# A change to a kernel

A Trainium2 kernel in raw Bass. Each change is traced through the code before it is run; then its result is given, and at the end why.

## The inputs

From the reference program:

~~~python
kernel_name = 'mk_macaron_d1_jaxref_r8_e076c8'
~~~

The reference program's inputs, by name, type and shape:

~~~text
L0_attn_hidden_states: float32 [8, 256, 256]
L0_attn_Wq: float32 [256, 192]
L0_attn_Wk: float32 [256, 192]
L0_attn_Wv: float32 [256, 384]
L0_attn_Wa: float32 [256, 6]
L0_attn_Wb: float32 [256, 6]
L0_attn_Wg: float32 [256, 384]
L0_attn_Wo: float32 [384, 256]
L0_attn_conv_wq: float32 [192, 4]
L0_attn_conv_wk: float32 [192, 4]
L0_attn_conv_wv: float32 [384, 4]
L0_attn_A_log: float32 [6]
L0_attn_dt_bias: float32 [6]
L0_attn_norm_weight: float32 [64]
L0_ffn_gate_w: float32 [8, 256]
L0_ffn_w1: float32 [8, 256, 176]
L0_ffn_w2: float32 [8, 176, 256]
L0_ffn_w3: float32 [8, 256, 176]
L0_ffn_sw1: float32 [256, 176]
L0_ffn_sw2: float32 [176, 256]
L0_ffn_sw3: float32 [256, 176]
~~~

## The kernel

This version passes the check below. Parts that the changes do not touch are left out, as marked.

~~~python
from contextlib import ExitStack
import concourse.bass as bass
from concourse import mybir
ALU = mybir.AluOpType
ACT = mybir.ActivationFunctionType
AX_X = mybir.AxisListType.X
F32 = mybir.dt.float32
F32R = mybir.dt.float32r
BF16 = mybir.dt.bfloat16
I32 = mybir.dt.int32
P = 128
B, T, D = 8, 256, 256
CH = 32
# ... lines 14 to 16 left out
NT = NG * NC
KD = D // P
NP = NT // 2
TOK = NT * P
E, HID = 8, 176
NE = E + 1
UP = 2 * HID
HH = HID // 2
# ... lines 25 to 27 left out
H, DK, DV = 6, 32, 64
QK, VD = H * DK, H * DV
FEAT = 2 * QK + VD
FM = FEAT // P
GAB = VD + 2 * H
KO = VD // P
INST = NT * H
IH = INST // 32
SENT = (6, 3, 3)
assert sum(SENT) * 8 == INST
TAPS = 4
PAD = TAPS - 1
EARLY = 2
POOL_ROWS = 3
EPS = 1e-5
GTOK = NC * P
GX = 2 * GTOK // P + E - 1
NX = NG * GX
MAXT = GTOK // P
TOP = 2
XR, YR, GR = 4, 4, 8
XS = 3
ZW = GX * D // 4
FRONT = 12
JOBS = ([("sh", n) for n in range(FRONT)] + [("ex", x) for x in range(NX)]
        + [("sh", n) for n in range(FRONT, NT)])
NJ = len(JOBS)
# ... lines 55 to 61 stand in the diff
def of_kind(kind, q):
    return sum(k == kind for k, _ in JOBS[:q + 1])
def used(total, ring, r):
    return (total - r + ring - 1) // ring
def shared_at(n):
    return [i for kind, i in JOBS if kind == "sh"].index(n) + 1
C_ID, C_TRI, C_STR, C_BLK = 0, P, 2 * P, 3 * P
C_INC = 4 * P
C_NST = C_INC + CH
C_TIE = C_NST + CH
C_TWO = C_TIE + E * E
C_ONE = C_TWO + E
C_LT = C_ONE + E
C_UPTO = C_LT + P
C_FULL = C_UPTO + E * E
C_SLOT = C_FULL + MAXT
C_ALL = C_SLOT + GX + 1
def constants(np):
    c = np.zeros((P, C_ALL), np.float32)
    p = np.arange(P)
    same = p[:, None] // CH == p[None, :] // CH
    c[:, C_ID:C_ID + P] = np.eye(P)
# ... lines 84 to 98 left out
def macaron(nc, x, wq, wk, wv, wg, wa, wb, wo, cwq, cwk, cwv, a_log, dt_bias, nw, gate_w,
# ... lines 100 to 103 left out
    def at(name, off, shape, dt=F32):
        n = 4
        for s in shape[1:]:
            n *= s
        assert off + n <= room, (name, off + n, room)
        return nc.alloc_sbuf_tensor_at(name, shape, dt, offset=base + off)
# ... lines 110 to 112 left out
    xres = at("xres", 0, [P, NT, D])
    xhi = at("xhi", 16 * KB, [P, KD, TOK], F32R)
    xlo = at("xlo", 32 * KB, [P, KD, TOK], F32R)
    xres = at("xres", 0, [P, NT, D])
# ... lines 117 to 119 left out
    ident = at("ident", o, [P, C_ALL])
    o += 4 * C_ALL
    stats = at("stats", o, [P, NT, 6])
    o += 4 * NT * 6
    moments = at("moments", o, [P, NT, 2])
    o += 4 * NT * 2
    vareps = at("vareps", o, [P, NT])
    o += 4 * NT
    stdev = at("stdev", o, [P, NT])
    o += 4 * NT
    rstd = at("rstd", o, [P, NT])
    o += 4 * NT
    offset = at("offset", o, [P, NT])
    o += 4 * NT
    cw = at("cw", o, [P, FM, TAPS])
    o += 4 * FM * TAPS
    alog, dtb = at("alog", o, [P, H]), at("dtb", o + 32, [P, H])
    o += 64
    nwt = at("nwt", o, [P, 1])
    o += 32
    gr = at("gr", o, [P, KD, E])
# ... lines 141 to 146 stand in the diff
    FA = XN + 4 * 4 * D
    triu = ident[:, C_TRI:C_TRI + P]
    strict = ident[:, C_STR:C_STR + P]
    blocks = ident[:, C_BLK:C_BLK + P]
    incl = ident[:, C_INC:C_INC + CH]
    nstrict = ident[:, C_NST:C_NST + CH]
    tie = ident[:, C_TIE:C_TIE + E * E]
    upto = ident[:, C_UPTO:C_UPTO + E * E].rearrange("p (a b) -> p a b", a=E)
    W13B = 4 * NE * KD * UP
    W2B = 4 * NE * 2 * D
    ffn = []
    for f in range(2):
        t = {}
        t["w13h"] = at(f"w13h_{f}", F, [P, NE, KD, UP], F32R)
        t["w13l"] = at(f"w13l_{f}", F + W13B, [P, NE, KD, UP], F32R)
        t["w2h"] = at(f"w2h_{f}", F + 2 * W13B, [HH, NE, 2, D], F32R)
        t["w2l"] = at(f"w2l_{f}", F + 2 * W13B + W2B, [HH, NE, 2, D], F32R)
        t["r13"] = at(f"r13_{f}", F + W13B if f == 0 else 16 * KB, [P, NE, KD, UP])
        t["r2"] = at(f"r2_{f}", F + 2 * W13B + W2B, [HH, NE, 2, D])
# ... lines 166 to 171 stand in the diff
                                ("less", [P, NG, NC, E], F32), ("m01", [P, NG, NC, TOP, E], F32),
                                ("mt", [P, NG, NC, TOP, E], F32), ("s01", [P, NG, NC, TOP], F32),
                                ("den", [P, NG, NC], F32), ("rden", [P, NG, NC], F32),
                                ("full", [P, NG, E, MAXT], F32), ("tiles", [P, NG, E], F32),
                                ("run", [P, NG, E, E], F32), ("ends", [P, NG, E], F32),
                                ("starts", [P, NG, E], F32), ("posb", [P, NG, NC, E], F32),
                                ("own", [P, NG, GX, E], F32), ("owned", [P, NG, GX], F32),
                                ("owner", [P, NG, 32], I32), ("posi", [P, NG, NC * TOP], I32),
                                ("c01", [P, NG, NC, TOP], F32), ("chosen", [P, NG, NC + 1, E], BF16),
                                ("before_b", [P, P], BF16), ("ones_b", [P, P], BF16)):
            if name == "owner":
                r = (r + 63) // 64 * 64
            t[name] = at(f"{name}_{f}", r, shape, dt)
            n = 2 if dt == BF16 else 4
            for d in shape[1:]:
                n *= d
            if name == "xin" and f == 0:
                zero = at("zero", r, [P, ZW])
                assert 4 * ZW <= 4 * XR * D + 4 * XS * KD * P
            if name == "yg":
                assert n >= 4 * NG * NC * E * E
# ... lines 193 to 199 left out
    wo_r = at("wo_r", o, [P, KO, D])
    AEND = o + 4 * KO * D
# ... lines 202 to 206 left out
    woh = at("woh", o, [P, KO, D], F32R)
    wol = at("wol", o + 4 * KO * D, [P, KO, D], F32R)
    o += 8 * KO * D
# ... lines 210 to 213 left out
    wgabh = at("wgabh", o, [P, KD, GAB], F32R)
    wgabl = at("wgabl", o + 4 * KD * GAB, [P, KD, GAB], F32R)
    o += 8 * KD * GAB
    cb = at("cb", o, [P, 2, B, PAD + T])
    o += 8 * B * (PAD + T)
    YS = o
    ysum0 = at("ysum0", YS, [P, B, T])
    y = at("y", o + 4 * B * T, [P, NG, NC, NQ, CH])
    o += 8 * B * T
    assert o <= FEND, (o, FEND)
    SL = 4 * INST * CH
    assert 12 * KD * FEAT >= SL and 2 * SL <= 8 * KD * (FEAT + GAB) + 4 * B * (PAD + T)
    dec = at("dec", BR, [P, INST, CH])
    kT = at("kT", BR + SL, [P, NT, QK])
    qgT = at("qgT", BR + 2 * SL, [P, NT, QK])
    kb = at("kb", YS, [P, NT // 2, QK])
    tt = at("tt", BR + 3 * SL, [P, INST, CH])
    assert o >= BR + 4 * SL
    ab = at("ab", o, [P, NT, 2 * H])
    o += 4 * NT * 2 * H
# ... lines 234 to 242 stand in the diff
    SB = 4 * NG * VD
    dlt, tmpS, tmpR = (at(n, TL + i * SB, [P, NG, VD]) for i, n in enumerate(["dlt", "tmpS", "tmpR"]))
    osq = tmpR
    assert 4 * IH * 256 <= SB
    tmpU = at("tmpU", TL, [P, IH, 256])
    tmpP = at("tmpP", TL + SB, [P, IH, POOL_ROWS * CH])
    oh = at("oh", TL + 3 * SB, [P, NG, KO, P], F32R)
    ol = at("ol", TL + 4 * SB, [P, NG, KO, P], F32R)
    R = at("R", XN, [P, NG, VD])
    rhsd = at("rhsd", TL, [P, INST, CH])
    ltn = at("ltn", TL, [P, INST, CH])
    sqs = [at("sq0", XN, [P, NT // 2, P]), at("sq1", TL + 4 * TOK, [P, NT // 2, P])]
    ysums = [ysum0, at("ysum1", TL, [P, B, T])] * (FM // 2)
    ysums[FM - 1] = at("ysum5", 40 * KB, [P, B, T])
    o = TL + 5 * SB
    assert o >= TL + SL
    kq = at("kq", 16 * KB, [P, 2, NT, QK])
    X = at("X", 16 * KB, [P, IH, CH, CH])
    U = at("U", 16 * KB + SL, [P, IH, CH, CH])
    S = at("S", 42 * KB, [P, 2, NG, VD])
    ps = ctx.enter_context(nc.psum_tensor("ps", [P, 8, 512], F32))
    sorted_x = [nc.dram_tensor(f"sorted_x{g}", [GX * P, D], F32, kind="Internal").ap() for g in range(NG)]
    sorted_y = [nc.dram_tensor(f"sorted_y{g}", [GX * P, D], F32, kind="Internal").ap() for g in range(NG)]
    tri_out = nc.dram_tensor("tri_out", [NQ, INST, CH, CH], F32, kind="Internal").ap()
    inv_in = nc.dram_tensor("inv_in", [NQ, INST, CH, CH], F32, kind="Internal").ap()
    names = (
        "x_in0 x_in1 const_in rw_sh rw_sd rw_p0 rw_p1 rw_p2 rw_p3 rw_2 rgate rattn small_in x_out0 x_out1 tri_w tri_r inv_w inv_a inv_r "
# ... lines 270 to 276 stand in the diff
        "u_init row_ok inv_ok "
        "r_ok R_ok d_ok dlt_ok o_ok o_ev su_ok S_ok "
        "ost_ok osd_ok on_ok ot_ok oh_ok ol_ok wo_ok wo_ev").split()
    s = {n: sem(n) for n in names + [f"xin{r}" for r in range(XR)] + [f"yst{r}" for r in range(YR)]
         + [f"yg{r}" for r in range(GR)]}
    def gview(r):
        return r.rearrange("p (c b t) -> p c b t", c=TPC, b=NQ)
    def acc3(pe, dst, lh, ll, rh, rl, start, stop, **kw):
        pe.matmul(dst, ll, rh, start=start, stop=False, **kw)
        pe.matmul(dst, lh, rl, start=False, stop=False, **kw)
        return pe.matmul(dst, lh, rh, start=False, stop=stop, **kw)
    block = ctx.enter_context(nc.Block())
    def evicted(f, q):
        if JOBS[q][0] == "ex":
            return s["y_ok"], NX * f + of_kind("ex", q)
        return s["sh_ok"], NT * f + of_kind("sh", q)
    @block.sync
    def _(sp):
        def load_up(f, e0, e1, sm):
            t = ffn[f]
            for k in range(KD):
                r = slice(k * P, (k + 1) * P)
                for w, sw, c in ((w1, sw1, slice(0, HID)), (w3, sw3, slice(HID, UP))):
# ... lines 300 to 304 left out
        def load_shared_down(f, sm):
            for k in range(2):
                sp.dma_start(ffn[f]["r2"][:, E, k, :], sw2[k * HH:(k + 1) * HH, :]).then_inc(s[sm], 16)
        def load_down(f):
            for k in range(2):
                sp.dma_start(ffn[f]["r2"][:, 0:E, k, :],
                             w2[:, k * HH:(k + 1) * HH, :].rearrange("e p d -> p e d")).then_inc(s["rw_2"], 16)
# ... lines 312 to 315 left out
        def clear_sorted(g):
            sp.wait_ge(s["zero_ok"], 1)
            rows = sorted_x[g].rearrange("(p r) d -> p (r d)", p=P)
            for i in range(GX * D // ZW):
                sp.dma_start(rows[:, i * ZW:(i + 1) * ZW], zero[:, :]).then_inc(s[f"zeroed{g}"], 16)
        def sorted_tiles(f):
            def load(i):
# ... lines 323 to 327 left out
                if i >= XR:
                    sp.wait_ge(s["t1_ok"], NX * f + i - XR + 1)
                sp.dma_start(ffn[f]["xin"][:, i % XR, :],
                             sorted_x[g][j * P:(j + 1) * P, :]).then_inc(s[f"xin{i % XR}"], 16)
            def store(i):
                g, j = divmod(i, GX)
                sp.wait_ge(s["y_ok"], NX * f + i + 1)
# ... lines 335 to 341 left out
        sp.dma_start(ident[:, :], consts[:, :]).then_inc(s["const_in"], 16)
# ... lines 343 to 408 left out
        for n in range(0, NT, 2):
            g, c = divmod(n, NC)
            sp.wait_ge(s["cmb_ok"], NT + n + 2)
# ... lines 412 to 417 left out
    def _(pe):
        def layernorm(ph, g):
            if ph == 0 and g == 0:
                pe.wait_ge(s["const_in"], 16)
            for n in range(g * NC, (g + 1) * NC):
# ... lines 423 to 427 left out
                for k in range(KD):
                    mm = pe.transpose(ps[:, m % 4, k * 2 * P + (n % 2) * P:k * 2 * P + (n % 2) * P + P],
                                      xn[:, src, k * P:(k + 1) * P], ident[:, C_ID:C_ID + P])
                mm.then_inc(s["tr_ok"], 1)
        def scores(f, g):
            if g == 0:
                pe.wait_ge(s["wgt_lo"], 1)
            for c in range(NC):
# ... lines 436 to 439 left out
                for k in range(KD):
                    mm = acc3(pe, ps[:, 4 + g, 256 + c * E:256 + (c + 1) * E], xhi[:, k, tok], xlo[:, k, tok],
                              gh[:, k, :], gl[:, k, :], k == 0, k == KD - 1, skip_group_check=True)
            mm.then_inc(s["sc_ok"], 1)
        def positions(f, g):
# ... lines 445 to 451 left out
            for n in range(NC):
                later = NC - n
                mm = pe.matmul(ps[:, 4 + g, 320 + (n + 1) * E:320 + (NC + 1) * E].rearrange("p (n e) -> p n e", e=E),
                               t["ones_b"][:, :], chosen[:, g, n:n + 1, :].broadcast_to((P, later, E)),
                               start=False, stop=(n == NC - 1), skip_group_check=True)
            mm.then_inc(s["pos_ok"], 1)
        def feed_forward(f):
            t = ffn[f]
            expert = {}
            def turn_in(q):
                x_ = JOBS[q][1]
                pe.wait_ge(s[f"xin{x_ % XR}"], 16 * (used(NX, XR, x_ % XR) * f + x_ // XR + 1))
                if x_ >= 2:
                    pe.wait_ge(s["xl_ok"], NX * f + x_ - 1)
                for k in range(KD):
                    mm = pe.transpose(ps[:, 2 + x_ % 2, k * P:(k + 1) * P], t["xin"][:, x_ % XR, k * P:(k + 1) * P],
                                      ident[:, C_ID:C_ID + P])
                mm.then_inc(s["t1_ok"], 1)
            def up(q):
                kind, i = JOBS[q]
                if q == 0:
                    pe.wait_ge(s["wlo_sh"], 2 * f + 1)
                if q in FIRST[:1]:
                    pe.wait_ge(s["wlo_p"], LOWS * f + PP)
                    pe.wait_ge(s["wlo_v"], LOWV * f + PAIRS - PP)
                if q >= 2:
                    pe.wait_ge(s["a_ok"], NJ * f + q - 1)
                dst = ps[:, q % 2, 0:UP]
                if kind == "sh":
                    pe.wait_ge(s["xlo_ok"], NP * 2 * f + i // 2 + 1)
                    tok = slice(i * P, (i + 1) * P)
                    for k in range(KD):
                        mm = acc3(pe, dst, xhi[:, k, tok], xlo[:, k, tok], t["w13h"][:, E, k, :], t["w13l"][:, E, k, :],
                                  k == 0, k == KD - 1)
                else:
                    pe.wait_ge(s["xl_ok"], NX * f + i + 1)
                    e = bass.ds(expert[i], 1)
                    for k in range(KD):
                        mm = acc3(pe, dst, t["xh"][:, i % XS, k, :], t["xl"][:, i % XS, k, :],
                                  t["w13h"][:, e, k, :].rearrange("p o c -> p (o c)"),
# ... lines 492 to 503 stand in the diff
                if q == 0:
                    pe.wait_ge(s["wlo_sh"], 2 * f + 2)
# ... lines 506 to 511 stand in the diff
                dst = ps[:, 6 + q % 2, 0:D]
                for k in range(2):
                    if kind == "sh":
                        wh, wl = t["w2h"][:, E, k, :], t["w2l"][:, E, k, :]
                    else:
                        e = bass.ds(expert[i], 1)
                        wh = t["w2h"][:, e, k, :].rearrange("p o c -> p (o c)")
# ... lines 519 to 525 stand in the diff
                    if q == FIRST[g] - 1:
                        pe.wait_ge(s["owner_ok"], NG * f + g + 1)
                        _, regs = nc.values_load_multi_w_load_instructions(
                            t["owner"][0:1, g, 0:GX], engines=[pe.engine], min_val=0, max_val=E - 1,
                            skip_runtime_bounds_check_because="a count of experts, cut off at the last one on VectorE")
                        expert.update({g * GX + j: v for j, v in enumerate(regs)})
                if q < NJ:
# ... lines 533 to 542 stand in the diff
            job = [0]
            def bank():
                n = job[0]
                job[0] += 1
                if n >= 4:
                    pe.wait_ge(s["pj_ev"], n - 3)
                return n % 4
            def features(m):
                for ch in range(NCHUNK):
                    n = bank()
                    c = slice(ch * CHUNK, (ch + 1) * CHUNK)
                    f = slice(m * P, (m + 1) * P)
                    for k in range(KD):
                        mm = acc3(pe, ps[:, n, :], wqkvh[:, k, f], wqkvl[:, k, f], xhi[:, k, c], xlo[:, k, c],
                                  k == 0, k == KD - 1)
                    mm.then_inc(s["pj_ok"], 1)
            def gate_tiles(r):
                for i in range(4 * r, 4 * r + 4):
                    n = bank()
                    c = slice(i * P, (i + 1) * P)
                    for k in range(KD):
                        mm = acc3(pe, ps[:, n, 0:GAB], xhi[:, k, c], xlo[:, k, c], wgabh[:, k, :], wgabl[:, k, :],
                                  k == 0, k == KD - 1)
                    mm.then_inc(s["pj_ok"], 1)
            def turn(m):
                pe.wait_ge(s["conv_ok"], m + 1)
                for r in range(4):
                    if m > 0:
                        pe.wait_ge(s["tq_ev"], 4 * (m - 1) + r + 1)
                    for i in range(4):
                        g, c = divmod(4 * r + i, NC)
                        mm = pe.transpose(ps[:, 4 + r, i * P:(i + 1) * P],
                                          y[:, g, c, :, :].rearrange("p b t -> p (b t)"),
                                          ident[:, C_ID:C_ID + P])
                    mm.then_inc(s["tq_ok"], 1)
# ... lines 578 to 588 left out
        def decays():
            pe.wait_ge(s["pj_ev"], FM * NCHUNK + NT)
            pe.wait_ge(s["g_ok"], 1)
            gall = small["g"][:, :, :].rearrange("p n h -> p (n h)")
            for r, m in enumerate((triu, strict, blocks)):
                mm = pe.matmul(ps[:, 0, r * INST:(r + 1) * INST], m, gall, start=True, stop=True)
            mm.then_inc(s["cum_ok"], 1)
# ... lines 596 to 604 left out
        def grams(turn):
            pe.wait_ge(s["dec_ok"], INST * CH // 512)
            pe.wait_ge(s["ge_ok"], 1)
            for i in range(INST):
# ... lines 609 to 617 left out
                for q in range(NQ):
                    r = slice(CH * q, CH * q + CH)
                    mm = pe.matmul(ps[r, bank, (i % 8) * 2 * CH:(i % 8 + 1) * 2 * CH], kT[r, n, f], kq[r, :, n, f],
                                   start=True, stop=True)
                if i % 8 == 7:
                    mm.then_inc(s["gm_ok"], 1)
            turn(FM - 1)
        def chunk_steps():
# ... lines 626 to 636 left out
            def predict(c):
                pe.wait_ge(s["S_ok"], c)
                for g, h, r, v in each():
                    mm = pe.matmul(ps[r, g, v], kT[r, g * NC + c, h * DK:(h + 1) * DK], S[r, c % 2, g, v],
                                   start=True, stop=True)
                mm.then_inc(s["r_ok"], 1)
            def within(c):
                for g, h, r, v in each():
                    mm = pe.matmul(ps[r, 4 + g, v], dec[r, (g * NC + c) * H + h, :], dlt[r, g, v],
                                   start=(c == 0 and h == 0), stop=True, skip_group_check=True)
                mm.then_inc(s["o_ok"], 1)
            def turn(c):
                pe.wait_ge(s["on_ok"], c + 1)
                for g in range(NG):
                    if c > 0:
                        pe.wait_ge(s["wo_ev"], NG * (c - 1) + g + 1)
                    for k in range(KO):
                        mm = pe.transpose(ps[:, 6 + g, k * P:(k + 1) * P],
                                          qkv[:, g * NC + c, 2 * QK + k * P:2 * QK + (k + 1) * P],
                                          ident[:, C_ID:C_ID + P])
                    mm.then_inc(s["ot_ok"], 1)
            def deltas(c):
# ... lines 659 to 661 left out
                for g, h, r, v in each():
                    mm = pe.matmul(ps[r, 2 + g, v], tt[r, (g * NC + c) * H + h, :], R[r, g, v],
                                   start=True, stop=True)
                mm.then_inc(s["d_ok"], 1)
# ... lines 666 to 670 left out
            def update(c):
                for g, h, r, v in each():
                    mm = pe.matmul(ps[r, g, v], qkv[r, g * NC + c, QK + h * DK:QK + (h + 1) * DK],
                                   dlt[r, g, v], start=True, stop=True)
                mm.then_inc(s["su_ok"], 1)
            def project_out(c):
                for g in range(NG):
                    pe.wait_ge(s["ol_ok"], NG * c + g + 1)
                    for k in range(KO):
                        mm = acc3(pe, ps[:, 6 + g, 0:D], oh[:, g, k, :], ol[:, g, k, :],
                                  woh[:, k, :], wol[:, k, :], k == 0, k == KO - 1)
                    mm.then_inc(s["wo_ok"], 1)
# ... lines 683 to 715 left out
    def _(act):
        def layernorm(ph, g):
            if g == 0 and ph == 1:
                act.wait_ge(s["moe_ok"], 1)
# ... lines 720 to 737 left out
            for m in range(base // 2, base // 2 + NP // 2):
                act.wait_ge(s["tr_ok"], NT * ph + 2 * m + 2)
                act.copy(xhi[:, :, m * 2 * P:(m + 1) * 2 * P],
# ... lines 741 to 747 left out
        def high_shared_up(f):
            act.wait_ge(s["rw_sh"], 16 * 4 * (f + 1))
            act.copy(ffn[f]["w13h"][:, E, :, :], ffn[f]["r13"][:, E, :, :]).then_inc(s["whi_sh"], 1)
        def high_shared_down(f):
            act.wait_ge(s["rw_sd"], 16 * 2 * (f + 1))
            act.copy(ffn[f]["w2h"][:, E, :, :], ffn[f]["r2"][:, E, :, :]).then_inc(s["whi_sh"], 1)
        def high_pair(f, p):
            act.wait_ge(s[f"rw_p{p}"], 16 * 4 * (f + 1))
            es = slice(2 * p, 2 * p + 2)
            act.copy(ffn[f]["w13h"][:, es, :, :], ffn[f]["r13"][:, es, :, :]).then_inc(s["whi_p"], 1)
        def high_down(f):
            act.wait_ge(s["rw_2"], 32 * (f + 1))
            act.copy(ffn[f]["w2h"][:, 0:E, :, :], ffn[f]["r2"][:, 0:E, :, :]).then_inc(s["whi_2"], 1)
        def feed_forward(f):
            t = ffn[f]
            def silu(q):
                act.wait_ge(s["up_ok"], NJ * f + q + 1)
                if q >= 2:
                    act.wait_ge(s["a_ok"], NJ * f + q - 1)
                act.activation(t["sil"][:, q % 2, :], ps[:, q % 2, 0:HID], ACT.Silu).then_inc(s["silu_ok"], 1)
            def high_in(q):
                i = JOBS[q][1]
                act.wait_ge(s["t1_ok"], NX * f + i + 1)
                if i >= XS:
                    act.wait_ge(s["up_ok"], NJ * f + EXJ[i - XS] + 1)
# ... lines 773 to 778 stand in the diff
                act.copy(t["ah"][:, q % 2, :, :],
                         ps[0:HH, 4 + q % 2, 0:D].rearrange("p (k t) -> p k t", k=2)).then_inc(s["ah_ok"], 1)
            def result(q):
                i = JOBS[q][1]
                act.wait_ge(s["dn_ok"], NJ * f + q + 1)
                uses = used(NX, YR, i % YR) * f + i // YR
# ... lines 785 to 799 stand in the diff
                act.wait_ge(s["cmb_ok"], NT + n + 2)
                for q in range(1, NQ, 2):
                    act.dma_start(out[g * NQ + q, c * CH:(c + 2) * CH].rearrange("(c t) d -> t c d", t=CH),
                                  xres[CH * q:CH * q + CH, n:n + 2, :]).then_inc(s["x_out1"], 16)
        def project():
            act.wait_ge(s["rattn"], 16 * 13)
            act.wait_ge(s["moe_ok"], 1)
            act.copy(wqkvh[:, :, :], wqkv_r[:, :, :]).then_inc(s["attn_hi"], 1)
            act.copy(wgabh[:, :, :], wgab_r[:, :, :]).then_inc(s["attn_hi"], 1)
        def convolve():
            act.wait_ge(s["wo_sc"], 1)
            act.copy(woh[:, :, :], wo_r[:, :, :]).then_inc(s["wo_sc"], 1)
            act.wait_ge(s["small_in"], 16 * 11)
            act.wait_ge(s["cbz"], 1)
            def silu_turned(m):
                for r in range(4):
                    act.wait_ge(s["tq_ok"], 4 * m + r + 1)
                    act.activation(qkv[:, 4 * r:4 * r + 4, m * P:(m + 1) * P],
                                   ps[:, 4 + r, :].rearrange("p (n f) -> p n f", n=4),
                                   ACT.Silu).then_inc(s["tq_ev"], 1)
            job = [0]
            def features(m):
                for ch in range(NCHUNK):
# ... lines 823 to 829 left out
                    act.copy(cb[:, m % 2, g * NQ:(g + 1) * NQ, t0:t0 + TPC * CH].rearrange(
# ... lines 831 to 837 left out
            def gate_tiles(r):
                for i in range(4 * r, 4 * r + 4):
# ... lines 840 to 843 left out
                    act.copy(ab[:, i, :], ps[:, n % 4, VD:GAB]).then_inc(s["pj_ev"], 1)
# ... lines 845 to 852 left out
            def decay_and_beta():
                act.wait_ge(s["z_ok"], 1)
                act.activation(small["ez"][:, :, :], small["az"][:, :, :], ACT.Exp, scale=-1.0).then_inc(s["ez_ok"], 1)
                act.activation(small["eb"][:, :, :], ab[:, :, H:2 * H], ACT.Exp, scale=-1.0).then_inc(s["ez_ok"], 1)
                act.activation(alog[:, :], alog[:, :], ACT.Exp).then_inc(s["ez_ok"], 1)
                act.wait_ge(s["w_ok"], 1)
                act.activation(small["lnw"][:, :, :], small["w"][:, :, :], ACT.Ln).then_inc(s["lnw_ok"], 1)
# ... lines 860 to 883 left out
        def chunk_steps():
            flat = "p n h -> p (n h)"
            def outputs(c):
                act.wait_ge(s["o_ok"], c + 1)
                act.wait_ge(s["R_ok"], c + 1)
                for g in range(NG):
                    e = act.copy(qkv[:, g * NC + c, 2 * QK:FEAT], ps[:, 4 + g, 0:VD])
                e.then_inc(s["o_ev"], 1)
            def high(c):
                for g in range(NG):
                    act.wait_ge(s["ot_ok"], NG * c + g + 1)
                    if c > 0:
                        act.wait_ge(s["wo_ok"], NG * (c - 1) + g + 1)
                    act.copy(oh[:, g, :, :].rearrange("p k t -> p (k t)"),
                             ps[:, 6 + g, 0:KO * P]).then_inc(s["oh_ok"], 1)
            def deltas(c):
                act.wait_ge(s["d_ok"], c + 1)
                act.copy(dlt[:, :, :], ps[:, 2:4, 0:VD]).then_inc(s["dlt_ok"], 1)
            def deviation(c):
                cs = slice(c * NG * H, (c + 1) * NG * H)
                act.wait_ge(s["ost_ok"], c + 1)
                act.activation(small["ostd"][:, :, :].rearrange(flat)[:, cs],
                               small["orms"][:, :, :].rearrange(flat)[:, cs], ACT.Sqrt).then_inc(s["osd_ok"], 1)
            for c in range(NC + 2):
                if 0 < c <= NC:
                    outputs(c - 1)
                if c >= 2:
                    high(c - 2)
                if c < NC:
                    deltas(c)
                if 0 < c <= NC:
# ... lines 915 to 920 stand in the diff
        sigmoid(0, 0)
        high_pair(0, 0)
        high_pair(0, 1)
        high_pair(0, 2)
        layernorm(0, 1)
        sigmoid(0, 1)
        high_pair(0, 3)
        high_down(0)
        feed_forward(0)
        project()
        layernorm(1, 0)
        layernorm(1, 1)
        convolve()
        chunk_steps()
        act.wait_ge(s["ot_ok"], NT)
        act.wait_ge(s["on_ok"], NC)
        high_shared_up(1)
        for p in range(PAIRS):
            high_pair(1, p)
        act.wait_ge(s["wo_ev"], NT)
        high_shared_down(1)
# ... lines 942 to 949 left out
    def _(pool):
        def constants_for_positions(f):
# ... lines 952 to 954 left out
            pool.tensor_copy(t["before_b"][:, :], ident[:, C_LT:C_LT + P]).then_inc(s["init_ok"], 1)
        def low_shared(f):
            t = ffn[f]
            for i, (w, r) in enumerate((("w13", "r13"), ("w2", "r2"))):
                pool.wait_ge(s["whi_sh"], 2 * f + i + 1)
                pool.tensor_tensor(t[w + "l"][:, E, :, :], t[r][:, E, :, :], t[w + "h"][:, E, :, :].bitcast(F32),
                                   ALU.subtract).then_inc(s["wlo_sh"], 1)
        def low_pair(f, p):
            t = ffn[f]
            pool.wait_ge(s["whi_p"], PAIRS * f + p + 1)
            for e in (2 * p, 2 * p + 1):
                ins = pool.tensor_tensor(t["w13l"][:, e, :, :], t["r13"][:, e, :, :], t["w13h"][:, e, :, :].bitcast(F32),
                                         ALU.subtract)
# ... lines 968 to 977 left out
        def gather(f, g):
# ... lines 979 to 981 left out
            for n in range(NC):
                for k in range(TOP):
                    slot = (g * NC + n) * TOP + k
                    if slot >= GR:
                        pool.wait_ge(s["cmb_ok"], NT * f + (slot - GR) // TOP + 1)
# ... lines 987 to 990 left out
        def attention():
            pool.wait_ge(s["moe_ok"], 1)
            pool.memset(cb[:, :, :, 0:PAD], 0.0).then_inc(s["cbz"], 1)
            pool.wait_ge(s["attn_hi"], 2)
            pool.tensor_tensor(wqkvl[:, :, :], wqkv_r[:, :, :], wqkvh[:, :, :].bitcast(F32),
                               ALU.subtract).then_inc(s["attn_lo"], 1)
            pool.tensor_tensor(wgabl[:, :, :], wgab_r[:, :, :], wgabh[:, :, :].bitcast(F32),
                               ALU.subtract).then_inc(s["attn_lo"], 1)
            pool.wait_ge(s["wo_sc"], 2)
            pool.tensor_tensor(wol[:, :, :], wo_r[:, :, :], woh[:, :, :].bitcast(F32),
                               ALU.subtract).then_inc(s["wo_sc"], 1)
# ... lines 1002 to 1004 left out
            gall = small["g"][:, :, :].rearrange("p n h -> p (n h)")
# ... lines 1006 to 1037 left out
            pool.tensor_tensor(vv, vv, small["beta"][:, :, :].unsqueeze(3).broadcast_to((P, NT, H, DV)),
# ... lines 1039 to 1059 left out
        pool.wait_ge(s["const_in"], 16)
        constants_for_positions(0)
        pool.wait_ge(s["wgt_hi"], 1)
        pool.tensor_tensor(gl[:, :, :], gr[:, :, :], gh[:, :, :].bitcast(F32), ALU.subtract).then_inc(s["wgt_lo"], 1)
# ... lines 1064 to 1082 left out
    def _(v):
# ... lines 1084 to 1101 left out
        def layernorm(ph, g):
# ... lines 1103 to 1107 left out
            def normal(n):
                if ph == 1 and n >= 4:
                    v.wait_ge(s["tr_ok"], NT * ph + n - 3)
                v.tensor_scalar(xn[:, n % 4 if ph == 1 else n, :], xres[:, n, :], moments[:, n, 0:1], rstd[:, n:n + 1],
                                ALU.subtract, ALU.mult).then_inc(s["xn_even"], 1)
# ... lines 1113 to 1115 left out
            for m in range(base // 2, base // 2 + NP // 2):
# ... lines 1117 to 1120 left out
                v.tensor_tensor(xlo[:, :, c], ps[:, m % 4, :].rearrange("p (k t) -> p k t", k=KD),
                                xhi[:, :, c].bitcast(F32), ALU.subtract).then_inc(s["xlo_ok"], 1)
        def low_pair(f, p):
# ... lines 1124 to 1126 left out
            v.tensor_tensor(t["w13l"][:, es, :, :], t["r13"][:, es, :, :], t["w13h"][:, es, :, :].bitcast(F32),
                            ALU.subtract).then_inc(s["wlo_v"], 1)
        def low_down(f):
            t = ffn[f]
            v.wait_ge(s["whi_2"], f + 1)
            v.tensor_tensor(t["w2l"][:, 0:E, :, :], t["r2"][:, 0:E, :, :], t["w2h"][:, 0:E, :, :].bitcast(F32),
                            ALU.subtract).then_inc(s["wlo_v"], 1)
        def route(f, g):
# ... lines 1135 to 1138 left out
            pick = ident[:, C_TWO:C_TWO + E].unsqueeze(1).broadcast_to((P, NC, E))
            pick1 = ident[:, C_ONE:C_ONE + E].unsqueeze(1).broadcast_to((P, NC, E))
# ... lines 1141 to 1147 left out
            link(v.tensor_tensor(rank, rank, less, ALU.subtract))
# ... lines 1149 to 1151 left out
            link(v.tensor_tensor(m01[:, :, 1, :], mt[:, :, 0, :], m01[:, :, 0, :], ALU.subtract))
# ... lines 1153 to 1159 left out
                                        op0=ALU.mult, op1=ALU.mult))
            v.wait_ge(s["pos_ok"], NG * f + g + 1)
            rows = ps[:, 4 + g, 320:320 + NC * E].rearrange("p (n e) -> p n e", e=E)
            total = ps[:, 4 + g, 320 + NC * E:320 + (NC + 1) * E]
            link(v.tensor_tensor(t["full"][:, g], total.unsqueeze(2).broadcast_to((P, E, MAXT)),
                                 ident[:, C_FULL:C_FULL + MAXT].unsqueeze(1).broadcast_to((P, E, MAXT)), ALU.is_gt))
            link(v.tensor_reduce(t["tiles"][:, g], t["full"][:, g], AX_X, ALU.add))
            link(v.tensor_tensor(t["run"][:, g], upto, t["tiles"][:, g].unsqueeze(1).broadcast_to((P, E, E)), ALU.mult))
            link(v.tensor_reduce(t["ends"][:, g], t["run"][:, g], AX_X, ALU.add))
            link(v.tensor_tensor(t["starts"][:, g], t["ends"][:, g], t["tiles"][:, g], ALU.subtract))
            link(v.scalar_tensor_tensor(out=t["posb"][:, g], in0=t["starts"][:, g].unsqueeze(1).broadcast_to((P, NC, E)),
                                        scalar=float(P), in1=rows, op0=ALU.mult, op1=ALU.add))
            link(v.tensor_tensor(mt, m01, t["posb"][:, g].unsqueeze(2).broadcast_to((P, NC, TOP, E)), ALU.mult))
            link(v.tensor_reduce(t["s01"][:, g], mt, AX_X, ALU.add))
            v.tensor_copy(t["posi"][:, g, :], t["s01"][:, g].rearrange("p n k -> p (n k)")).then_inc(s["posi_ok"], 1)
            link(v.tensor_tensor(t["own"][:, g], ident[:, C_SLOT:C_SLOT + GX].unsqueeze(2).broadcast_to((P, GX, E)),
                                 t["ends"][:, g].unsqueeze(1).broadcast_to((P, GX, E)), ALU.is_gt))
            link(v.tensor_reduce(t["owned"][:, g], t["own"][:, g], AX_X, ALU.add))
            v.tensor_scalar(t["owner"][:, g, 0:GX], t["owned"][:, g], float(E - 1), None, ALU.min).then_inc(s["owner_ok"], 1)
        def feed_forward(f):
            t = ffn[f]
# ... lines 1181 to 1187 stand in the diff
                i = JOBS[q][1]
                v.wait_ge(s["xh_ok"], NX * f + i + 1)
                if i >= XS:
                    v.wait_ge(s["up_ok"], NJ * f + EXJ[i - XS] + 1)
# ... lines 1192 to 1202 stand in the diff
                v.scalar_tensor_tensor(out=xres[:, n, :], in0=ps[:, 6 + q % 2, 0:D], scalar=0.5, in1=xres[:, n, :],
                                       op0=ALU.mult, op1=ALU.add).then_inc(s["sh_ok"], 1)
            def combine(n):
                g, c = divmod(n, NC)
                v.wait_ge(s["sh_ok"], NT * f + shared_at(n))
                for k in range(TOP):
                    slot = (n * TOP + k) % GR
                    v.wait_ge(s[f"yg{slot}"], 16 * (used(NT * TOP, GR, slot) * f + n * TOP // GR + 1))
                    ins = v.scalar_tensor_tensor(out=xres[:, n, :], in0=t["yg"][:, slot, :], scalar=t["c01"][:, g, c, k:k + 1],
                                                 in1=xres[:, n, :], op0=ALU.mult, op1=ALU.add)
                    if k == 0:
                        link(ins)
                ins.then_inc(s["cmb_ok"], 1)
                if f == 0:
                    v.wait_ge(s["cmb_ok"], n + 1)
# ... lines 1218 to 1233 stand in the diff
                        combine(n)
            for n in range(NC, NT):
                combine(n)
            v.wait_ge(s["cmb_ok"], NT * (f + 1))
            v.sem_inc(s["moe_ok"], 1)
        def convolve():
            m_ = small
            def tap(m, i):
                link(v.scalar_tensor_tensor(out=ysums[m][:, :, :], in0=cb[:, m % 2, :, i:i + T],
                                            scalar=cw[:, m, i:i + 1], in1=ysums[m][:, :, :],
                                            op0=ALU.mult, op1=ALU.add))
            def taps(m):
                v.wait_ge(s["tap_ok"], m + 1)
                v.wait_ge(s["cbz"], 1)
                for i in range(1, PAD):
                    tap(m, i)
            def last_tap(m):
                if m > 0:
                    v.wait_ge(s["tq_ok"], 4 * m)
                for b in range(B):
# ... lines 1254 to 1267 left out
            def softplus_in():
# ... lines 1269 to 1273 left out
                v.scalar_tensor_tensor(out=m_["az"][:, :, :], in0=m_["z"][:, :, :], scalar=-1.0,
                                       in1=m_["z"][:, :, :], op0=ALU.mult, op1=ALU.max).then_inc(s["z_ok"], 1)
            def softplus_mid():
                v.wait_ge(s["ez_ok"], 3)
                link(v.tensor_scalar(m_["w"][:, :, :], m_["ez"][:, :, :], 1.0, None, ALU.add))
                v.tensor_scalar(m_["isone"][:, :, :], m_["w"][:, :, :], 1.0, None, ALU.is_equal).then_inc(s["w_ok"], 1)
                link(v.tensor_scalar(m_["eb"][:, :, :], m_["eb"][:, :, :], 1.0, None, ALU.add))
                v.reciprocal(m_["beta"][:, :, :], m_["eb"][:, :, :]).then_inc(s["beta_ok"], 1)
            def decay():
                v.wait_ge(s["lnw_ok"], 1)
                v.wait_ge(s["w_ok"], 1)
                v.tensor_tensor(m_["lnw"][:, :, :], m_["lnw"][:, :, :], m_["isone"][:, :, :], ALU.add)
                link(v.scalar_tensor_tensor(out=m_["w"][:, :, :], in0=m_["w"][:, :, :], scalar=-1.0,
                                            in1=m_["isone"][:, :, :], op0=ALU.add, op1=ALU.add))
                link(v.reciprocal(m_["w"][:, :, :], m_["w"][:, :, :]))
                link(v.tensor_tensor(m_["lnw"][:, :, :], m_["lnw"][:, :, :], m_["ez"][:, :, :], ALU.mult))
                link(v.tensor_tensor(m_["lnw"][:, :, :], m_["lnw"][:, :, :], m_["w"][:, :, :], ALU.mult))
                link(v.scalar_tensor_tensor(out=m_["sp"][:, :, :], in0=m_["z"][:, :, :], scalar=0.0,
                                            in1=m_["lnw"][:, :, :], op0=ALU.max, op1=ALU.add))
# ... lines 1293 to 1312 left out
            for r in range(2):
# ... lines 1314 to 1320 left out
                v.tensor_tensor(kb[:, :, :].rearrange("p n (h d) -> p n h d", h=H), k4,
                                small["beta"][:, half, :].unsqueeze(3).broadcast_to((P, NT // 2, H, DK)),
# ... lines 1323 to 1342 left out
        def from_start():
# ... lines 1344 to 1348 left out
            link(v.tensor_tensor(small["bG"][:, :, :], small["beta"][:, :, :], G4, ALU.mult))
# ... lines 1350 to 1366 left out
        def chunk_steps():
# ... lines 1368 to 1370 left out
            def residues(c):
# ... lines 1372 to 1376 left out
                bg = small["bG"][:, c:NT:NC, :].unsqueeze(3).broadcast_to((P, NG, H, DV))
                link(v.tensor_tensor(tmpR[:, :, :].rearrange(heads, h=H),
                                     ps[:, 0:2, 0:VD].rearrange(heads, h=H), bg, ALU.mult))
                v.tensor_tensor(R[:, :, :], vb, tmpR[:, :, :], ALU.subtract).then_inc(s["R_ok"], 1)
# ... lines 1381 to 1385 left out
            def low(c):
                for g in range(NG):
                    v.wait_ge(s["oh_ok"], NG * c + g + 1)
                    v.tensor_tensor(ol[:, g, :, :].rearrange("p k t -> p (k t)"), ps[:, 6 + g, 0:KO * P],
                                    oh[:, g, :, :].rearrange("p k t -> p (k t)").bitcast(F32),
                                    ALU.subtract).then_inc(s["ol_ok"], 1)
            def mean_square(c):
                cs = slice(c * NG * H, (c + 1) * NG * H)
                ov = qkv[:, c:NT:NC, 2 * QK:FEAT]
                rms = small["orms"][:, :, :].rearrange(flat)[:, cs]
# ... lines 1396 to 1406 left out
            def normalize(c):
                ov = qkv[:, c:NT:NC, 2 * QK:FEAT]
                ov4 = ov.rearrange(heads, h=H)
                std = small["ostd"][:, :, :].rearrange(flat)[:, c * NG * H:(c + 1) * NG * H]
# ... lines 1411 to 1415 left out
            def residual(c):
                for g in range(NG):
                    n = g * NC + c
                    v.wait_ge(s["wo_ok"], NG * c + g + 1)
                    v.tensor_tensor(xres[:, n, :], xres[:, n, :], ps[:, 6 + g, 0:D], ALU.add).then_inc(s["wo_ev"], 1)
# ... lines 1421 to 1473 left out
def kernel(**inputs):
# ... lines 1475 to 1491 left out
    args.append(nc.dram_tensor("out_0_dram", (B, T, D), _mybir.dt.float32, kind="ExternalOutput").ap())
# ... lines 1493 to 1495 left out
~~~

## The check

Each version is built for the chip and then run in the instruction-level simulator with its race detector on. The run must end, and the outputs must be finite and agree with the reference within bounds. A version can fail by a data race, a semaphore race, a deadlock, NaN or inf, wrong values, a read of memory that it has not written, or a refusal by the build. The simulator fills memory that was never written with NaN and refuses most reads of bytes that still belong to an earlier tile.

## Change 1, to the kernel above

~~~diff
--- before.py
+++ after.py
@@ -55,7 +55,7 @@
 EXJ = [q for q, (kind, _) in enumerate(JOBS) if kind == "ex"]
 FIRST = [EXJ[g * GX] for g in range(NG)]
 LAST = [EXJ[g * GX + GX - 1] for g in range(NG)]
-POS1 = 4
+POS1 = 2
 PAIRS = E // 2
 PP = 3
 LOWS, LOWV = PP, PAIRS - PP + 1
@@ -141,6 +141,8 @@
     gh = at("gh", o + 4 * KD * E, [P, KD, E], F32R)
     gl = at("gl", o + 8 * KD * E, [P, KD, E], F32R)
     o += 12 * KD * E
+    ident_r = at("ident_r", o, [P, P], F32R)
+    o += 4 * P
     XN = (o + 63) // 64 * 64
     xn = at("xn", XN, [P, NT, D])
     F = XN + 4 * NT * D
@@ -166,6 +168,7 @@
         r = F + 2 * W13B + 2 * W2B
         for name, shape, dt in (("xin", [P, XR, D], F32), ("xh", [P, XS, KD, P], F32R), ("xl", [P, XS, KD, P], F32R),
                                 ("sil", [P, 2, HID], F32), ("a", [P, 2, HID], F32),
+                                ("th", [P, 2, HID], F32R), ("tl", [P, 2, HID], F32R),
                                 ("ah", [HH, 2, 2, P], F32R), ("al", [HH, 2, 2, P], F32R),
                                 ("ysb", [P, YR, D], F32), ("yg", [P, GR, D], F32),
                                 ("sc", [P, NG, NC, E], F32), ("rank", [P, NG, NC, E], F32),
@@ -234,9 +237,11 @@
     ss_qk = at("ss_qk", o, [P, NT, 2 * H])
     o += 4 * NT * 2 * H
     small = {}
-    for n in ["z", "az", "ez", "w", "lnw", "isone", "sp", "g", "eb", "beta", "bG", "orms", "ostd"]:
+    for n in ["z", "az", "ez", "w", "lnw", "isone", "sp", "g", "eb", "beta"]:
         small[n] = at("sm_" + n, o, [P, NT, H])
         o += 4 * NT * H
+    for n, dead in (("bG", 5), ("orms", 3), ("ostd", 2)):
+        small[n] = at("sm_" + n, o - 4 * NT * H * dead, [P, NT, H])
     ge = at("ge", o, [P, 3, INST])
     o += 12 * INST
     TL = o
@@ -270,7 +275,7 @@
         "init_ok zero_ok zeroed0 zeroed1 whi_sh whi_p whi_2 wlo_sh wlo_p wlo_v wgt_hi wgt_lo attn_hi attn_lo wo_sc "
         "st_ok ln_var ln_sd offset_ok xn_even xn_odd tr_ok xhi_ok xlo_ok "
         "sc_ok sig_ok chosen_ok pos_ok posi_ok owner_ok disp0 disp1 "
-        "t1_ok xh_ok xl_ok up_ok silu_ok a_ok t2_ok ah_ok al_ok dn_ok y_ok sh_ok cmb_ok moe_ok "
+        "t1_ok xh_ok xl_ok up_ok silu_ok a_ok idr_ok th_ok tl_ok t2_ok ah_ok al_ok dn_ok y_ok sh_ok cmb_ok moe_ok "
         "cbz pj_ok pj_ev tap_ok conv_ok tq_ok tq_ev dch "
         "sq_ok l2_ss l2_sd unit_ok q_unit z_ok ez_ok w_ok lnw_ok g_ok beta_ok "
         "cum_ok ge_ok rhsd_ok dec_ok kb_ok qk_ok kT_ok qT_ok mask_ok gm_ok gm_ev scaled_ok kE_ok "
@@ -492,12 +497,16 @@
                                   t["w13l"][:, e, k, :].rearrange("p o c -> p (o c)"), k == 0, k == KD - 1)
                 mm.then_inc(s["up_ok"], 1)
             def turn_hidden(q):
-                pe.wait_ge(s["a_ok"], NJ * f + q + 1)
+                if q == 0:
+                    pe.wait_ge(s["idr_ok"], 1)
+                pe.wait_ge(s["tl_ok"], NJ * f + q + 1)
                 if q >= 2:
+                    pe.wait_ge(s["ah_ok"], NJ * f + q - 1)
                     pe.wait_ge(s["al_ok"], NJ * f + q - 1)
-                for k in range(2):
-                    mm = pe.transpose(ps[0:HH, 4 + q % 2, k * P:(k + 1) * P], t["a"][:, q % 2, k * HH:(k + 1) * HH],
-                                      ident[:, C_ID:C_ID + P])
+                for i, part in enumerate(("th", "tl")):
+                    for k in range(2):
+                        mm = pe.matmul(ps[0:HH, 4 + q % 2, (2 * i + k) * P:(2 * i + k + 1) * P],
+                                       t[part][:, q % 2, k * HH:(k + 1) * HH], ident_r[:, :], start=True, stop=True)
                 mm.then_inc(s["t2_ok"], 1)
             def down(q):
                 kind, i = JOBS[q]
@@ -506,6 +515,7 @@
                 if q in FIRST[:1]:
                     pe.wait_ge(s["wlo_p"], LOWS * f + LOWS)
                     pe.wait_ge(s["wlo_v"], LOWV * f + LOWV)
+                pe.wait_ge(s["ah_ok"], NJ * f + q + 1)
                 pe.wait_ge(s["al_ok"], NJ * f + q + 1)
                 if q >= 2:
                     pe.wait_ge(*evicted(f, q - 2))
@@ -519,7 +529,7 @@
                         wl = t["w2l"][:, e, k, :].rearrange("p o c -> p (o c)")
                     mm = acc3(pe, dst, t["ah"][:, q % 2, k, :], t["al"][:, q % 2, k, :], wh, wl, k == 0, k == 1)
                 mm.then_inc(s["dn_ok"], 1)
-            for q in range(NJ + 2):
+            for q in range(NJ + 3):
                 if q == POS1:
                     positions(f, 1)
                 for g in range(NG):
@@ -533,10 +543,10 @@
                     up(q)
                 if q + 2 < NJ and JOBS[q + 2][0] == "ex":
                     turn_in(q + 2)
-                if 1 <= q <= NJ:
-                    turn_hidden(q - 1)
-                if q >= 2:
-                    down(q - 2)
+                if 2 <= q <= NJ + 1:
+                    turn_hidden(q - 2)
+                if q >= 3:
+                    down(q - 3)
         def project():
             pe.wait_ge(s["xlo_ok"], 2 * NP)
             pe.wait_ge(s["attn_lo"], 2)
@@ -773,6 +783,11 @@
                 act.copy(t["xh"][:, i % XS, :, :],
                          ps[:, 2 + i % 2, 0:D].rearrange("p (k t) -> p k t", k=KD)).then_inc(s["xh_ok"], 1)
             def high_hidden(q):
+                act.wait_ge(s["a_ok"], NJ * f + q + 1)
+                if q >= 2:
+                    act.wait_ge(s["t2_ok"], NJ * f + q - 1)
+                act.copy(t["th"][:, q % 2, :], t["a"][:, q % 2, :]).then_inc(s["th_ok"], 1)
+            def high_turned(q):
                 act.wait_ge(s["t2_ok"], NJ * f + q + 1)
                 if q >= 2:
                     act.wait_ge(s["dn_ok"], NJ * f + q - 1)
@@ -785,15 +800,17 @@
                 if uses:
                     act.wait_ge(s[f"yst{i % YR}"], 16 * uses)
                 act.copy(t["ysb"][:, i % YR, :], ps[:, 6 + q % 2, 0:D]).then_inc(s["y_ok"], 1)
-            for q in range(NJ + 2):
+            for q in range(NJ + 3):
                 if q < NJ:
                     silu(q)
                 if q + 2 < NJ and JOBS[q + 2][0] == "ex":
                     high_in(q + 2)
                 if 1 <= q <= NJ:
                     high_hidden(q - 1)
-                if q >= 2 and JOBS[q - 2][0] == "ex":
-                    result(q - 2)
+                if 2 <= q <= NJ + 1:
+                    high_turned(q - 2)
+                if q >= 3 and JOBS[q - 3][0] == "ex":
+                    result(q - 3)
         def store_results():
             for n in range(0, NT, 2):
                 g, c = divmod(n, NC)
@@ -915,6 +932,8 @@
                     deviation(c - 1)
         act.wait_ge(s["rgate"], 32)
         act.copy(gh[:, :, :], gr[:, :, :]).then_inc(s["wgt_hi"], 1)
+        act.wait_ge(s["const_in"], 16)
+        act.copy(ident_r[:, :], ident[:, C_ID:C_ID + P]).then_inc(s["idr_ok"], 1)
         layernorm(0, 0)
         high_shared_up(0)
         high_shared_down(0)
@@ -1181,7 +1200,8 @@
             def product(q):
                 v.wait_ge(s["silu_ok"], NJ * f + q + 1)
                 if q >= 2:
-                    v.wait_ge(s["t2_ok"], NJ * f + q - 1)
+                    v.wait_ge(s["th_ok"], NJ * f + q - 1)
+                    v.wait_ge(s["tl_ok"], NJ * f + q - 1)
                 v.tensor_tensor(t["a"][:, q % 2, :], t["sil"][:, q % 2, :], ps[:, q % 2, HID:UP],
                                 ALU.mult).then_inc(s["a_ok"], 1)
             def low_in(q):
@@ -1192,11 +1212,17 @@
                 v.tensor_tensor(t["xl"][:, i % XS, :, :], ps[:, 2 + i % 2, 0:D].rearrange("p (k t) -> p k t", k=KD),
                                 t["xh"][:, i % XS, :, :].bitcast(F32), ALU.subtract).then_inc(s["xl_ok"], 1)
             def low_hidden(q):
+                v.wait_ge(s["th_ok"], NJ * f + q + 1)
+                if q >= 2:
+                    v.wait_ge(s["t2_ok"], NJ * f + q - 1)
+                v.tensor_tensor(t["tl"][:, q % 2, :], t["a"][:, q % 2, :], t["th"][:, q % 2, :].bitcast(F32),
+                                ALU.subtract).then_inc(s["tl_ok"], 1)
+            def low_turned(q):
                 v.wait_ge(s["ah_ok"], NJ * f + q + 1)
                 if q >= 2:
                     v.wait_ge(s["dn_ok"], NJ * f + q - 1)
-                v.tensor_tensor(t["al"][:, q % 2, :, :], ps[0:HH, 4 + q % 2, 0:D].rearrange("p (k t) -> p k t", k=2),
-                                t["ah"][:, q % 2, :, :].bitcast(F32), ALU.subtract).then_inc(s["al_ok"], 1)
+                v.tensor_copy(t["al"][:, q % 2, :, :],
+                              ps[0:HH, 4 + q % 2, D:2 * D].rearrange("p (k t) -> p k t", k=2)).then_inc(s["al_ok"], 1)
             def add_shared(q):
                 n = JOBS[q][1]
                 v.wait_ge(s["dn_ok"], NJ * f + q + 1)
@@ -1218,16 +1244,18 @@
                     e = v.bn_stats(stats[:, n, :], xres[:, n, :])
                     if c == NC - 1:
                         e.then_inc(s["st_ok"], 1)
-            for q in range(NJ + 2):
+            for q in range(NJ + 3):
                 if q < NJ:
                     product(q)
                 if q + 2 < NJ and JOBS[q + 2][0] == "ex":
                     low_in(q + 2)
                 if 1 <= q <= NJ:
                     low_hidden(q - 1)
-                if q >= 2 and JOBS[q - 2][0] == "sh":
-                    add_shared(q - 2)
-                if q == 2:
+                if 2 <= q <= NJ + 1:
+                    low_turned(q - 2)
+                if q >= 3 and JOBS[q - 3][0] == "sh":
+                    add_shared(q - 3)
+                if q == 1:
                     route(f, 1)
                 for n in range(NC):
                     if q == LAST[0] + 8 + 2 * n:
~~~

### Trace

1. The hunks in order:
 - `POS1` goes from 4 to 2.
 - `ident_r` is added, 512 bytes.
 - `th` and `tl` are added, [P,2,176] F32R, 1408 bytes each.
 - `bG`, `orms` and `ostd` move onto old slots of `small`.
 - Semaphores `idr_ok`, `th_ok` and `tl_ok` are new.
 - PE: `turn_hidden` becomes four F32R matmuls into banks 4/5, columns 0:512. `down` gains an `ah_ok` wait. The loop has NJ+3 trips, with turn lag 2 and down lag 3.
 - ACT: `high_hidden` now writes `th`, `high_turned` writes `ah`, and `result` has lag 3. `ident_r` is filled before `layernorm(0, 0)`.
 - DVE: `product` waits on `th_ok` and `tl_ok`. `low_hidden` writes `tl`, `low_turned` copies columns 256:512 to `al`, and `add_shared` has lag 3. `route(f, 1)` moves to q == 1.

2. Numbers. NG=2, NC=8, NT=16, E=8, GX=16+7=23, NX=46, NJ=62. Jobs 0..11 are shared, 12..57 expert, 58..61 shared. FIRST is 12 and 35; LAST[0] is 34.

3. Space. C_ALL is 880, so `ident` takes 3520 bytes. In the ffn part, `r` gains 512 bytes, then 2816 for `th`/`tl`. Taking 48 KiB as the start of the constants (that line is left out), F is near 70720, `r` near 158272, and the end near 199 KB. That end, of the ffn part alone, is more than 5 KiB below 208 KiB; the raw attention weights (`wo_r` among them) still lie behind it. The attention part gains 512 bytes and loses 3*384=1152, so its end falls by 640. `zero` needs 5888 bytes against 7168; its assert does not change.

4. Does the wider `turn_hidden` overwrite live routing data? `scores` uses bank 4+g, columns 256:320, and `positions` uses 320:392. The four matmuls cover 0:512, on quadrants 0-2. For bank 4, job 0 waits `tl_ok` 1. DVE issues that tl after `route(f,0)`, whose PSUM read of `rows` is linked. ACT's sigmoid reads precede its `th_ok`. For bank 5, job 1 is turned at q=3 and waits `tl_ok` 2. That is `low_hidden(1)` in DVE trip 2, after `route(f,1)` in trip 1. The move of route closes the overlap.

5. Does the moved route block? DVE trip 1 is `product(1)`, `low_hidden(0)`, then route, which waits `pos_ok` 2. PE reaches `positions(f,1)` at q=2 after `up(0)` and `up(1)` only, with no hidden turn before it. `low_hidden(0)` needs `th_ok` 1, given by ACT trip 1 after `a_ok` 1. No loop of waits there. The body of `positions` at its start is left out; its matmuls in bank 5 now follow the scores directly. The Trainium skill says that a first_mm clears bits over bank × quadrants. The scores' last k==0 matmul does so on all four, and only its own columns are set after. Columns 320 onward come out clear, as before on quadrant 3.

6. Can the four F32R matmuls in one bank hurt each other? Each has `start=True, stop=True` and disjoint columns, and none accumulates. The skill states that bits are cleared and not data, so the earlier pieces stay. `th` is [128,88] stationary, `ident_r` [128,128] moving, output [88,128]: legal.

7. Ring trip by hand, q=20:
 - PE: `up(20)` needs a of 18; `turn_in(22)`; `turn_hidden(18)` needs tl 18 and ah/al 16; `down(17)` needs ah/al 17 and eviction of 15.
 - ACT: `silu(20)`, `high_in(22)`, `high_hidden(19)` (a 19, t2 17), `high_turned(18)` (t2 18, dn 16), `result(17)`.
 - DVE: `product(20)` (th/tl 18), `low_in(22)`, `low_hidden(19)` (th 19), `low_turned(18)` (ah 18), `add_shared` for 17.

 dn 16 comes from PE trip 19 and t2 17 from PE trip 19. ah 17 and al 17 come from trip 19 of ACT and DVE. Every wait refers to an earlier trip or to an earlier item of the same trip.

8. Ends. Trip 62: `high_hidden(61)`, `turn_hidden(60)`, `down(59)`. Trip 63: `turn_hidden(61)`, `high_turned(61)`, `low_turned(61)`, `down(60)`. Trip 64: `down(61)` and `add_shared(61)`. All 62 counts are made per f, so `NJ * f` bases hold for f=1. The last `combine` trigger is 34+8+14=56, inside 65 trips.

9. Buffer reuse. `a[q%2]` is rewritten after th and tl of q-2 are done. `th[q%2]` waits t2 of q-2, which itself followed `tl_ok`, so DVE's read of th is over. `tl` waits t2 too. Bank 4+q%2 is rewritten after both `ah_ok` and `al_ok` of q-2. ACT reads the bank, then DVE after `ah_ok`: no collision. `ah`/`al` wait `dn_ok`. `sil` keeps its `a_ok` wait.

10. `ident_r`: ACT waits `const_in` 16 and writes it; PE waits `idr_ok` 1 before the first use. It lies below XN, out of the attention overlays, so f=1 finds it intact.

11. Aliases. Behind `beta` (1), `eb` (2), `g` (3), `sp` (4), `isone` (5): `bG` lies on `isone`, `orms` on `g`, `ostd` on `eb`. `isone` is last read in `decay`, in a linked op on DVE, and `bG` is written by DVE in `from_start`. `g` is read by PE's `decays` and by Pool's `gall`; `orms` comes in the chunk steps, behind `cum_ok` and `dec_ok` work. `eb` is last read by DVE's reciprocal, and ACT writes `ostd` after `ost_ok`. Pool's lines with `gall` are partly left out, but its product feeds the decays used by the chunks.

12. Values. th + tl splits `a`; times identity gives each part back, and `ah`, `al` take those parts. The old split was the same pair made after the turn. `low_turned` copies columns D:2*D, where i=1 puts `tl`. It agrees.

13. Does the later result starve SP? `down` of expert i runs in PE trip 15+i, behind `turn_in` of job 17+i, that is expert i+5; before it was i+4. `result` of i therefore needs load i+5 issued first. SP runs `load` and `store` on one queue; `load(i)` waits t1 of i-4, which is early enough. The order of `store(i)` against `load(i+5)` is in lines left out (335 to 341). A store lag of 4 would close a cycle between these two, 5 or more would not close that one. The printed lines do not decide it.

14. Expert registers: `down` of 32..34 now comes at 35..37, after the second load at q=34. `expert.update` uses keys 23..45, so keys 20..22 stay.

15. Forecast. No fault is certain. The riskiest new access is `turn_hidden(1)` over the routing columns of bank 5, closed by `tl_ok` 2 behind `route(f, 1)`. The open risk is a deadlock by SP's unseen store lag. A pass is expected.

Verdict before the run: it passes the check (chance of passing: 73 in 100).

### Result

The version passed the check. It also gave the right result on a Trainium2 chip.

## Why change 1 passed

A near version failed with a data race:

~~~text
PsumBankConflict: PSUM bank conflict (core 0): DVE READ(ps) and the earlier Activation READ(ps) both use PSUM bank 4, partitions 0-31, and nothing orders them: the earlier instruction is Activation instruction #35 and engine DVE is only synchronized with Activation instructions through #34.
Prior Instruction I-10549 : ACT TensorCopy wait:S[t2_ok]>=1 out=[dt.float32r@ah_0_85_set:[[512, 88], [1, 256]]] in=[dt.float32@ps_set+2048:[[4096, 88], [1, 256]]]  update:S[ah_ok]++1
Current Instruction I-13428 : DVE TensorCopy wait:S[t2_ok]>=1 out=[dt.float32r@al_0_86_set:[[512, 88], [1, 256]]] in=[dt.float32@ps_set+2304:[[4096, 88], [1, 256]]]  update:S[al_ok]++1
~~~

From that version to this one:

~~~diff
--- before.py
+++ after.py
@@ -56,5 +56,5 @@
 FIRST = [EXJ[g * GX] for g in range(NG)]
 LAST = [EXJ[g * GX + GX - 1] for g in range(NG)]
-POS1 = 4
+POS1 = 2
 PAIRS = E // 2
 PP = 3
@@ -1219,5 +1219,5 @@
                                 ALU.subtract).then_inc(s["tl_ok"], 1)
             def low_turned(q):
-                v.wait_ge(s["t2_ok"], NJ * f + q + 1)
+                v.wait_ge(s["ah_ok"], NJ * f + q + 1)
                 if q >= 2:
                     v.wait_ge(s["dn_ok"], NJ * f + q - 1)
@@ -1256,5 +1256,5 @@
                 if q >= 3 and JOBS[q - 3][0] == "sh":
                     add_shared(q - 3)
-                if q == 2:
+                if q == 1:
                     route(f, 1)
                 for n in range(NC):
~~~

The change splits the turned hidden values over one PSUM bank. `high_turned` reads columns 0:256 on ACT and `low_turned` reads columns 256:512 on DVE. Nothing in the data forces an order between two reads of different columns, but the Trainium skill says that two engines must not access one bank × quadrant together, reads against reads included. The message states the same per bank and partitions.

This version orders them with `v.wait_ge(s["ah_ok"], NJ * f + q + 1)`: ACT's copy raises `ah_ok` on completion, and DVE reads after it. In the near version that line waited for `t2_ok`, the semaphore that also releases ACT. The message shows it for job 0: both I-10549 (`ps_set+2048`) and I-13428 (`ps_set+2304`) wait `t2_ok>=1`, in bank 4, and DVE is synchronized with ACT only through #34, while the copy is #35.

The kernel before the change had the same `ah_ok` wait, because DVE subtracted `ah`.

The other two hunks guard another place. With `POS1 = 4`, `turn_hidden(1)` would write bank 5, columns 0:512, at PE trip 3, before the positions matmuls at columns 320:392. Those matmuls would likely overwrite turned data in these columns before `low_turned(1)` reads it (the message stops at the bank conflict).

The trace in hindsight. The forecast was right. Step 9 decided it: ACT reads the bank, "then DVE after `ah_ok`: no collision", the exact ordering that the near version lacked. Steps 4 and 5 closed the other real risk: job 1 is turned at PE trip 3, behind `tl_ok` 2, which DVE gives in trip 2 after `route(f, 1)` in trip 1.

One detail is false: step 7 lists `add_shared` for 17, but by step 2 job 17 is an expert job, so in trip 20 DVE adds nothing and only ACT's `result(17)` evicts it. The waits that the step checks are not affected. Step 15 names bank 5's routing columns as the riskiest access; the near run faulted at step 9's place.

Step 13 left SP's store lag open, on left-out lines; the pass settles that it closes no cycle. Steps 3, 5 and 11 also leaned partly on left-out lines (the base and limit of the space, the start of `positions`, Pool's use of `gall`); the pass shows no fault at those places.

To carry over. When a PSUM tile is widened so that ACT and DVE each copy out their own columns of one bank, check that one read waits on the other's completion semaphore; a shared wait on the matmul leaves the two reads unordered.
